# A change to a kernel

A Trainium2 kernel in raw Bass. Each change is traced through the code before it is run; then its result is given, and at the end why.

## The inputs

From the reference program:

~~~python
kernel_name = 'mk_gnn_preln_d4_gnn_r8_5c631a'
~~~

The reference program's inputs, by name, type and shape:

~~~text
x: float32 [12500, 64]
src: int32 [200000]
dst: int32 [200000]
edge_attr_64: float32 [200000, 64]
edge_weight: float32 [200000]
edge_weight_n2: float32 [200000]
L0_gnn_msg_W1: float32 [192, 64]
L0_gnn_msg_b1: float32 [64]
L0_gnn_msg_W2: float32 [64, 64]
L0_gnn_msg_b2: float32 [64]
L0_gnn_upd_W1: float32 [128, 64]
L0_gnn_upd_b1: float32 [64]
L0_gnn_upd_W2: float32 [64, 64]
L0_gnn_upd_b2: float32 [64]
L1_gnn_W: float32 [64, 64]
L1_gnn_b: float32 [64]
L1_gnn_deg_coeff: float32 [2]
L1_gnn_coeff_param: float32 [3]
L1_gnn_scale_param: float32 [1]
L2_gnn_W1_l: float32 [64, 64]
L2_gnn_b1_l: float32 [64]
L2_gnn_W1_r: float32 [64, 64]
L2_gnn_W2_l: float32 [64, 64]
L2_gnn_b2_l: float32 [64]
L2_gnn_W2_r: float32 [64, 64]
L3_gnn_attn_w: float32 [128, 1]
L3_gnn_lin_w: float32 [64, 128]
L3_gnn_lin_b: float32 [64]
~~~

## The kernel

This version passes the check below. Parts that the changes do not touch are left out, as marked.

~~~python
from contextlib import ExitStack
import concourse.bass as bass
from concourse import mybir
P = 128
D = 64
TPC = 8
CE = P * TPC
U = 8
LEAD = 4
HOTS = 4
KEPT = (2, 6)
KRING = 6
EARLY = (2, 3)
GT = 10
XG = 42
NEG = -1.0e30
BIG = 1.0e30
TOP = 96
SB = 256
TG = 30
# ... lines 21 to 23 left out
JP = TG // 2
# ... lines 25 to 33 left out
        self.sem, self.before = sem, 0
    def at(self, g):
        return self.before + g + 1
def gnn_kernel(nc, a, out):
    N, E = a["x"].shape[0], a["src"].shape[0]
    def loop(eng, start, end):
        return nc.Fori(start, end, engines=bass.OrderedEngineSet([eng.engine]), hint_back_edge=True)
    C = -(-E // CE)
    NG = -(-(N + P) // (2 * P * GT)) * 2
    NT = NG * GT
    NPAD = NT * P
# ... lines 45 to 49 left out
    NGR = -(-E // GE)
    NSB = -(-N // SB)
    TWICE_G = NGR * GE - E
    assert NGR % 2 and NSB % 2 and NSB // 2 == 24 and E >= GE
    with ExitStack() as ctx:
        def sb(name, shape, dt=F32):
            return ctx.enter_context(nc.sbuf_tensor(name, shape, dt))
        def sem(name):
            return ctx.enter_context(nc.semaphore(name))
# ... lines 59 to 73 left out
        soft = dram("soft", (NPAD, D + 2))
        kept_chunks = [c for c in range(C - 1) if c % U in KEPT]
        kept_rows = dram("kept_rows", (len(kept_chunks), P, TPC * D))
        soft_dst = dram("soft_dst", (NPAD, 1))
        X = sb("X", [P, NT, D])
        acc = sb("acc", [P, NPAD])
# ... lines 80 to 82 left out
        base_i = sb("base_i", [1, C], I32)
        rounds_i = sb("rounds_i", [1, 1], I32)
        ident = sb("ident", [P, P])
# ... lines 86 to 88 left out
        small = sb("small", [P, 32])
# ... lines 90 to 94 left out
        rounds2_i = sb("rounds2_i", [1, 1], I32)
        rounds3_i = sb("rounds3_i", [1, 1], I32)
        rebuild3_i = sb("rebuild3_i", [1, 1], I32)
        rebuild_i = sb("rebuild_i", [1, 1], I32)
        upper = sb("upper", [P, P], BF16)
        select = sb("select", [P, 2 * TG], BF16)
        before_j = sb("before_j", [TG, TG], BF16)
        ones30 = sb("ones30", [TG, P], BF16)
# ... lines 103 to 108 stand in the diff
        w_msg2 = sb("w_msg2", [D + 1, D])
        w_msg2T = sb("w_msg2T", [D, D + 1])
        w_fold = sb("w_fold", [D + 1, D + 1])
        w_upd2 = sb("w_upd2", [D + 1, D])
        w_att = sb("w_att", [D + 1, D])
        w_r1 = sb("w_r1", [D + 1, D])
        w_l1 = sb("w_l1", [D, D])
        w_r2 = sb("w_r2", [D + 1, D])
# ... lines 117 to 122 left out
        ps = ctx.enter_context(nc.psum_tensor("ps", [P, 8, 512], F32))
# ... lines 124 to 127 left out
        def hold(eng):
            eng.sem_inc(s_held, 1)
        def bc(v, shape):
            return v.broadcast_to(shape)
# ... lines 132 to 138 left out
        def by_edge(v, lo, n):
            return v[lo:lo + n * CE].rearrange("(c p j) -> p c j", p=P, j=TPC)
        s_z = sem("zeroed")
        with nc.Block() as block:
            W1, U1 = a["L0_gnn_msg_W1"], a["L0_gnn_upd_W1"]
            loads += [
                (X[:, 0:FULL, :], a["x"][0:FULL * P].rearrange("(t p) d -> p t d", p=P)),
                (X[0:TAIL, FULL, :], a["x"][FULL * P:N]),
# ... lines 147 to 168 left out
            def _(sp):
                sp.wait_ge(s_z, 4)
# ... lines 171 to 174 left out
            def _(act):
                act.wait_ge(s_z, 4)
                with nc.allow_non_contiguous_dma("columns of small weights"):
# ... lines 178 to 182 left out
            def _(pool):
                pool.memset(ident[:], 0.0).then_inc(s_i, 1)
                pool.memset(lower[:], 1.0).then_inc(s_i, 1)
                pool.iota(iota_f[:], [[1, P]], base=0, channel_multiplier=0, allow_small_or_imprecise_dtypes=True).then_inc(s_i, 1)
                pool.iota(trash[:], [[1, 1]], base=N, channel_multiplier=1, allow_small_or_imprecise_dtypes=True).then_inc(s_i, 1)
                pool.wait_ge(s_i, 4)
                pool.affine_select(out=ident[:], in_=ident[:], compare_op=ALU.not_equal, fill=1.0, base=0,
# ... lines 190 to 206 left out
            def _(dve):
                dve.memset(X[:, FULL:NT, :], 0.0).then_inc(s_z, 1)
                dve.memset(w_in[D:D + 1, 0:D], 0.0).then_inc(s_z, 1)
                dve.memset(w_own[D:D + 1, D:D + 2], 0.0).then_inc(s_z, 1)
                dve.memset(w_edge[:], 0.0).then_inc(s_z, 1)
                dve.memset(w_hm[:], 0.0).then_inc(s_z, 1)
                dve.memset(w_fold[:, D:D + 1], 0.0).then_inc(s_z, 1)
                dve.wait_ge(s_z, 6)
                dve.memset(w_hm[D:D + 1, D:D + 1], 1.0).then_inc(s_z, 1)
                dve.memset(w_fold[D:D + 1, D:D + 1], 1.0).then_inc(s_z, 1)
# ... lines 217 to 227 stand in the diff
        outs = [0, 0]
        keepN = keep[:].rearrange("p (t d) -> p t d", d=D)
        psT = ps[0:D, 0:3, :].rearrange("p b q -> p (b q)")
        SPAN, PB = 66, 7
        parts = [(b, PB * b, min(PB, GT - PB * b)) for b in range(-(-GT // PB))]
        FIRST, SECOND = 3, 5
        def tiles_of(b, n, lo, hi):
            return ps[:, b, 0:n * SPAN].rearrange("p (t m) -> p t m", m=SPAN)[:, :, lo:hi]
        def each(v, n=GT):
            return v.rearrange("p (t o) -> p t o", o=1).broadcast_to([P, n, D])
# ... lines 238 to 250 left out
        def phase(name, take, plan, rows, early=None, counting=None):
            with ExitStack() as scratch:
                used = []
                def pair(n, shape):
                    return [scratch.enter_context(nc.sbuf_tensor(f"{name}_{n}{k}", shape, F32)) for k in range(2)]
# ... lines 256 to 258 left out
                zN, zT, rN = (pair("zN", [P, GT, D]), pair("zT", [D + 1, GT * P]), pair("rN", [P, GT, D + 1])) if take == "msg" else (None,) * 3
                tN = pair("tN", [P, GT, D]) if take in (None, "sage1", "sage2", "soft") else None
                tS = pair("tS", [P, GT, 1])
                rest = rN if take == "msg" else xc
# ... lines 263 to 278 left out
                def store(k):
                    table, buf, cols, step, _ = rows[k]
                    def f(sp, g, s, turn):
                        after(sp, step, g)
                        hold(sp)
                        with nc.allow_non_contiguous_dma("a column of scores"):
                            sp.dma_start(node_rows(table, g), group_of(T, g)[:, :, 0:cols] if buf == "T" else src_of[buf][s][:, :, 0:cols]).then_inc(out_sem[k][s], 16)
# ... lines 286 to 530 left out
                if take in ("prop", "sage1", "sage2"):
                    @block.gpsimd
                    def _(pool):
                        for g in range(NG):
                            nodes = slice(g * (GT * P), (g + 1) * (GT * P))
                            if take != "prop":
                                after(pool, "sums", g)
                            done(pool.memset(acc[0:TOP, nodes], 0.0), "zeroed")
                            if take == "sage2":
                                done(pool.memset(acc[TOP:TOP + 1, nodes], NEG), "no_max")
            for k in range(len(rows)):
# ... lines 542 to 546 left out
        gathered = [sem(f"gathered{k}") for k in range(U)]
# ... lines 548 to 551 left out
        def zero_records():
            half = REC0 + 3300
            with nc.Block() as block:
                @block.vector
                def _(dve):
                    dve.memset(acc[:, REC0:half], 0.0).then_inc(s_acc0, 1)
                @block.gpsimd
                def _(pool):
                    pool.memset(acc[:, half:REC1], 0.0).then_inc(s_acc0, 1)
                    pool.memset(acc[:, DST0:DST1], 0.0).then_inc(s_acc0, 1)
        def move_bases(dve, to_start):
            if to_start:
                dve.tensor_copy(base_bc[:], base0[:]).then_inc(s_next, 1)
            else:
                dve.tensor_scalar(base_bc[:], base_bc[:], float(P), float(N), ALU.add, ALU.min).then_inc(s_next, 1)
            dve.drain()
# ... lines 568 to 574 stand in the diff
                kept_in = {h: scope.enter_context(nc.semaphore(f"{name}_kept{h}")) for h in kept}
                def buf(n, shape, dt=F32, k=2):
                    return [scope.enter_context(nc.sbuf_tensor(f"{name}_{n}{i}", shape, dt)) for i in range(k)]
# ... lines 578 to 584 stand in the diff
                    B[n] = buf(n, shape, dt, k)
                load_inc = 16 * ((win_table is not None) + edges)
                with nc.Block() as block:
                    @block.vector
                    def _(dve):
                        if "msg" in B:
                            for m in B["msg"]:
                                dve.memset(m[:, :, D:D + 1], 1.0).then_inc(s_const, 1)
                            n_const[0] += len(B["msg"])
                            dve.wait_ge(s_const, n_const[0])
                        move_bases(dve, True)
                rounds = nc.values_load(rounds_i[0:1, 0:1], min_val=1, max_val=NT)
                with nc.Fori(0, rounds) as r:
                    def at(c, back=0):
                        return c + (1 + U - back)
                    def chunks(eng, *stages):
                        def iteration(i, k, hi):
                            for lag, body in stages:
                                s = k - lag
                                if s < hi and not (isinstance(i, int) and i * U + s < 0):
                                    body((i * U) + s, s % U, i + (s // U + 1), isinstance(i, int) and i * U + s == C - 1)
                        for k in range(U):
                            iteration(0, k, U)
                        with loop(eng, 1, C // U) as i:
                            for k in range(U):
                                iteration(i, k, U)
                        for k in range(C % U + max(lag for lag, _ in stages)):
                            iteration(C // U, k, C % U)
                    def wait_gather(eng, h, turn):
                        if h in kept:
# ... lines 615 to 617 left out
                    def wait_loads(eng, h, turn):
                        eng.wait_ge(loaded[h % 2], turn * (U // 2 * load_inc) + (h // 2 + 1 - U // 2) * load_inc)
                    K = dict(S=S, B=B, at=at, rows_user=rows_user, oh_user=oh_user, wait_gather=wait_gather, wait_loads=wait_loads, chunks=chunks)
                    def run(eng, key):
                        chunks(eng, *[(lag, lambda c, h, turn, last, f=f: f(K, eng, c, h, turn)) for lag, f in programs[key]])
                    def gather(eng, c, h, turn):
                        if h in kept:
                            return
                        eng.wait_ge(S[rows_user], at(c, U))
                        eng.wait_ge(S["idx"], at(c))
                        hold(eng)
                        for j in range(TPC):
                            if j and j % 2 == 0:
                                user, back = paces[j // 2 - 1]
                                if not (isinstance(c, int) and at(c, back) <= 0):
                                    eng.wait_ge(S[user], at(c, back))
                                    hold(eng)
                            gather_tile(eng, h, j)
                    def gather_tile(eng, h, j):
                        eng.indirect_dma_start(B["G"][h][:, j, :], None, src_table, bass.IndirectOffsetOnAxis(
                            ap=B["idx"][h][:, j:j + 1], axis=0)).then_inc(gathered[h], 16)
                    with nc.Block() as block:
                        if load_inc:
                            @block.sync
                            def _(sp):
                                def body(c, h, turn, last):
                                    b = h % 2
                                    if win_table is not None:
                                        first = sp.value_load(base_i[0:1, bass.ds(c, 1)], min_val=0, max_val=N)
# ... lines 647 to 653 stand in the diff
                                        lo = E - CE if last else c * CE
                                        rows = a["edge_attr_64"][bass.ds(lo, CE), :].rearrange("(p j) d -> p j d", j=TPC)
                                        sp.dma_start(B["edge"][b][:], rows).then_inc(loaded[b], 16)
                                def load_kept(c, h, turn, last):
                                    if h in kept:
                                        sp.wait_ge(S[rows_user], at(c, U))
                                        hold(sp)
                                        q = (turn + -1) * len(kept) + kept.index(h)
                                        sp.dma_start(B["G"][h][:].rearrange("p j d -> p (j d)"), kept_rows[bass.ds(q, 1)].rearrange("o p n -> p (o n)")).then_inc(kept_in[h], 16)
# ... lines 663 to 667 left out
                        def _(dve):
                            for s in S.values():
                                dve.sem_inc(s, U)
                            run(dve, "dve")
                            dve.wait_ge(S[last_stage], at(C - 1))
# ... lines 673 to 679 left out
                    with nc.Block() as block:
                        @block.gpsimd
                        def _(eng):
                            landed = [(k not in kept) * (C // U + (k < C % U)) * (16 * TPC) for k in range(U)]
# ... lines 684 to 688 left out
                        def _(sp):
                            for s in [*S.values(), *loaded, *kept_in.values(), s_held]:
# ... lines 691 to 693 left out
        def wide(v, m):
            return v.rearrange("p (j o) -> p j o", o=1).broadcast_to([P, TPC, m])
        iota_all = iota_f[:].rearrange("p (o n) -> p o n", o=1).broadcast_to([P, TPC, P])
        banks = lambda b: ps[:, b:b + 2, :].rearrange("p b q -> p (b q)").rearrange("p (j n) -> p j n", n=P)
        def one_hot(K, dve, c, h, turn):
            S, B, at, b = K["S"], K["B"], K["at"], h % 2
            dve.tensor_scalar(B["drel"][b][:], cols_of(dstf, c), base_bc[:, bass.ds(c, 1)], None, ALU.subtract).then_inc(S["drel"], 1)
            dve.wait_ge(S[K["oh_user"]], at(c, HOTS))
            dve.wait_ge(S["drel"], at(c))
            dve.tensor_tensor(B["OH"][h % HOTS][:], iota_all, wide(B["drel"][b][:], P), ALU.is_equal).then_inc(S["oh"], 1)
        def copy_indices(K, act, c, h, turn):
            S, B, at = K["S"], K["B"], K["at"]
            act.wait_ge(S[K["rows_user"]], at(c, U))
            hold(act)
            act.activation(B["idx"][h][:], cols_of(srci, c), ACT.Copy).then_inc(S["idx"], 1)
        def turn_one_hot(K, pe, c, h, turn):
            S, B, at, b = K["S"], K["B"], K["at"], h % 2
            pe.wait_ge(S["oh"], at(c))
            pe.wait_ge(S["oht"], at(c, 1))
            for j in range(TPC):
                ins = pe.transpose(banks(0)[:, j, :], B["OH"][h % HOTS][:, j, :], ident[:])
            ins.then_inc(S["oh_turned"], 1)
        def take_one_hot(K, act, c, h, turn, user):
            S, B, at, b = K["S"], K["B"], K["at"], h % 2
            act.wait_ge(S["oh_turned"], at(c))
            act.wait_ge(S[user], at(c, 2))
            act.activation(B["OHT"][b][:], banks(0), ACT.Copy).then_inc(S["oht"], 1)
        def sum_by_node(K, pe, rows, m, c, h):
            S, B, at = K["S"], K["B"], K["at"]
            pe.wait_ge(S["acc"], at(c, 2))
            for j in range(TPC):
                ins = pe.matmul(ps[0:m, 6 + h % 2, 0:P], rows(j), B["OH"][h % HOTS][:, j, :], start=(j == 0), stop=(j == TPC - 1))
            ins.then_inc(S["sums"], 1)
        def add_sums(K, dve, m, c, h):
            S, at = K["S"], K["at"]
            first = dve.value_load(base_i[0:1, bass.ds(c, 1)], min_val=0, max_val=N)
            dve.wait_ge(S["sums"], at(c))
            dve.wait_ge(S["acc"], at(c, 1))
            w = acc[0:m, bass.ds(first, P)]
            dve.tensor_tensor(w, w, ps[0:m, 6 + h % 2, 0:P], ALU.add).then_inc(S["acc"], 1)
        def msg_dve_split(K, dve, c, h, turn):
# ... lines 735 to 738 left out
            dve.tensor_copy(hi, B["win"][b][:]).then_inc(S["wp_hi"], 1)
            dve.wait_ge(S["wp_hi"], at(c))
            dve.tensor_tensor(B["wrest"][b][:], B["win"][b][:], hi, ALU.subtract).then_inc(S["wp_rest"], 1)
# ... lines 742 to 744 left out
            dve.tensor_tensor(lo, B["wrest"][b][:], mid, ALU.subtract).then_inc(S["wp_lo"], 1)
        def msg_dve(K, dve, c, h, turn):
            S, B, at, b = K["S"], K["B"], K["at"], h % 2
            dve.wait_ge(S["pre"], at(c))
            dve.wait_ge(S["sums"], at(c, 2))
            K["wait_gather"](dve, h, turn)
            dve.tensor_tensor(B["msg"][b][:, :, 0:D], ps[:, 4 + b, :].rearrange("p (j d) -> p j d", d=D), B["G"][h][:], ALU.add).then_inc(S["summed"], 1)
        def msg_dve_add(K, dve, c, h, turn):
            add_sums(K, dve, D + 1, c, h)
        def msg_act_prep(K, act, c, h, turn):
# ... lines 755 to 757 left out
            act.activation(B["edgeT"][b][:], banks(2)[:, 0:TPC // 2, :], ACT.Copy).then_inc(S["edgeT"], 1)
        def msg_act(K, act, c, h, turn):
            S, B, at, b = K["S"], K["B"], K["at"], h % 2
            act.wait_ge(S["summed"], at(c))
            act.activation(B["msg"][b][:, :, 0:D], B["msg"][b][:, :, 0:D], ACT.Relu).then_inc(S["msg"], 1)
# ... lines 763 to 771 left out
        def msg_pe(K, pe, c, h, turn):
            S, B, at, b = K["S"], K["B"], K["at"], h % 2
            pe.wait_ge(S["edgeT"], at(c))
            pe.wait_ge(S["oht"], at(c))
# ... lines 776 to 784 left out
        def msg_pe_sum(K, pe, c, h, turn):
            S, B, at, b = K["S"], K["B"], K["at"], h % 2
            pe.wait_ge(S["msg"], at(c))
# ... lines 788 to 811 left out
        def group_setup():
            with ExitStack() as scope:
                def buf(n, shape, dt=F32):
                    return scope.enter_context(nc.sbuf_tensor("g_" + n, shape, dt))
                src_i, dst_i, ew, ew2, dst = g_src_i, g_dst_i, g_ew, g_ew2, g_dst
                src, blk, part, soft_p = (buf(n, [P, NGR, TG]) for n in ("src", "blk", "part", "softplus"))
# ... lines 818 to 820 left out
                with nc.Block() as block:
# ... lines 822 to 829 left out
                    def _(dve):
# ... lines 831 to 833 left out
                        dve.scalar_tensor_tensor(soft_p[:], ew2, -1.0, ew2, ALU.mult, ALU.min).then_inc(plus, 1)
# ... lines 835 to 837 left out
                        dve.tensor_scalar(part[:], src[:], 1.0 / SB, 0.5 / SB - 0.5, ALU.mult, ALU.add).then_inc(made, 1)
                        dve.wait_ge(made, 3)
                        dve.tensor_scalar(blk[:], part[:], ROUND, ROUND, ALU.add, ALU.subtract).then_inc(made, 1)
# ... lines 841 to 844 left out
                        dve.tensor_scalar(recs[:, :, 1, :], part[:], 1.0, None, ALU.add).then_inc(made, 1)
# ... lines 846 to 854 left out
                        dve.tensor_tensor(ew, ew, part[:], ALU.mult).then_inc(weighed, 1)
# ... lines 856 to 862 left out
                        dve.tensor_tensor(recs[:, :, 4, :], ew, recs[:, :, 3, :], ALU.subtract).then_inc(weighed, 1)
# ... lines 864 to 882 left out
                    def _(act):
                        act.wait_ge(plus, 1)
                        act.activation(soft_p[:], soft_p[:], ACT.Exp).then_inc(plus, 1)
                        act.wait_ge(plus, 2)
                        act.activation(soft_p[:], soft_p[:], ACT.Ln, bias=small[:, 1:2]).then_inc(plus, 1)
# ... lines 888 to 905 left out
        def clear_beside(pool):
            for lo, hi in ((0, REC0), (REC1 + TPC * D, KEPT0), (KEPT0 + 3 * TPC * D, DST0), (DST1 + 2 * TPC * D, NPAD)):
                pool.memset(acc[:, lo:hi], 0.0).then_inc(s_acc0, 1)
        def finish_kept(pool):
# ... lines 910 to 914 left out
            pool.memset(acc[:, REC1:REC1 + TPC * D], 0.0).then_inc(s_acc0, 1)
            pool.memset(acc[:, DST1:DST1 + 2 * TPC * D], 0.0).then_inc(s_acc0, 1)
            pool.memset(acc[:, KEPT0:KEPT0 + 3 * TPC * D], 0.0).then_inc(s_acc0, 1)
            pool.inc_swdge_sem(gathered[0:KRING], [n * (16 * TPC) for n in count], mode="sub")
        def build_slots(name, groups, depth, final):
            with ExitStack() as scope:
# ... lines 921 to 923 left out
                loaded = [scope.enter_context(nc.semaphore(f"{name}_loaded{k}")) for k in range(depth)]
                left = [scope.enter_context(nc.semaphore(f"{name}_left{k}")) for k in range(depth)]
                def buf(n, shape, dt=F32, k=depth):
                    return [scope.enter_context(nc.sbuf_tensor(f"{name}_{n}{i}", shape, dt)) for i in range(k)]
# ... lines 928 to 932 left out
                oh, carry, totS = buf("oh", [P, JP, NSB, 2], BF16), buf("carry", [TG, JP, NSB, 2], BF16), buf("totS", [TG, NSB, 2], BF16)
# ... lines 934 to 936 left out
                cols, ids, rows = buf("cols", [P, 2, NSB]), buf("ids", [P, 2 * NSB], BF16), buf("rows", [2 * NSB, P], BF16)
# ... lines 938 to 941 left out
                def at(g, back=0):
                    return g + (1 + depth - back)
# ... lines 944 to 961 left out
                def sp_body(sp, g, b, turn):
                    sp.wait_ge(S["fields"], at(g, depth))
                    hold(sp)
                    sp.dma_start(recb[b][:].rearrange("p k j -> p (k j)"), rec_b[bass.ds(g, 1)].rearrange("o p n -> p (o n)")).then_inc(loaded[b], 16)
                    sp.dma_start(recf[b][:], rec_f[bass.ds(g, 1)].rearrange("o p n -> p (o n)")).then_inc(loaded[b], 16)
                def sp_store(sp, g, b, turn):
                    sp.wait_ge(S["rows"], at(g))
                    sp.wait_ge(S["base"], at(g))
                    hold(sp)
                    sp.dma_start(srow[bass.ds(g, 1)].rearrange("o (s n) -> (o s) n", n=P), rows[b][0:NSB, :]).then_inc(left[b], 16)
                    sp.dma_start(pair_rows[:, 0, bass.ds(g * P, P)], rows[b][0:NSB, :]).then_inc(left[b], 16)
                    sp.dma_start(pair_rows[:, 1, bass.ds(g * P, P)], rows[b][NSB:2 * NSB, :]).then_inc(left[b], 16)
                    sp.dma_start(dcol[bass.ds(g, 1)].rearrange("o p n -> p (o n)"), cols[b][:, 0, :]).then_inc(left[b], 16)
                    sp.dma_start(bcol[:, bass.ds(g * NSB, NSB)], cols[b][:, 1, :]).then_inc(left[b], 16)
                def dve_body(dve, g, b, turn):
# ... lines 977 to 981 left out
                    else:
                        field, target = lambda k: recb[b][:, k, :], recf[b][:]
                        dve.wait_ge(loaded[b], (turn + 1) * 32)
                    dve.tensor_tensor(oh[b][:], iota_s[:], over_s(field(0), NSB), ALU.is_equal).then_inc(S["oh"], 1)
                    dve.tensor_scalar(dlo[b][:], target, gbase[:, bass.ds(g, 1)], -1.0, ALU.subtract, ALU.subtract).then_inc(S["dlo"], 1)
                    dve.tensor_scalar(t[b][:, 0, :], target, gbase[:, bass.ds(g, 1)], SB / 2 - 0.5, ALU.subtract, ALU.subtract).then_inc(S["off"], 1)
                    dve.wait_ge(S["routed"], at(g, depth))
                    dve.wait_ge(S["oh"], at(g))
# ... lines 990 to 993 left out
                    dve.tensor_tensor(carry[b][:], over_j(totS[b][:]), over_s(before_j[:], NSB), ALU.mult).then_inc(S["carry"], 1)
# ... lines 995 to 998 left out
                    dve.tensor_tensor(t[b][:, 1, :], t[b][:, 0, :], t[b][:, 0, :], ALU.mult).then_inc(S["inside"], 1)
                    dve.wait_ge(S["cnt"], at(g))
                    dve.tensor_tensor(flat(prod[b][:]).rearrange("p (k n) -> p k n", n=NB), ps[:, 1:4, 0:NB], flat(oh[b][:]).rearrange("p (k n) -> p k n", n=NB),
                                      ALU.mult).then_inc(S["prod"], 1)
# ... lines 1003 to 1006 left out
                    dve.tensor_scalar(t[b][:, 3, :], t[b][:, 2, :], gstate[:, 2:3], -1.0, ALU.subtract, ALU.subtract).then_inc(S["late"], 1)
# ... lines 1008 to 1176 left out
        STEPS, BATCH, RING = NSB // 2 + 1, 5, 5
# ... lines 1178 to 1181 left out
        def att_slots():
            with ExitStack() as scope:
# ... lines 1184 to 1194 left out
                with nc.Fori(0, rounds) as r:
                    with ExitStack() as inner:
                        def buf(n, shape, dt=F32, k=2):
                            return [inner.enter_context(nc.sbuf_tensor(f"att_{n}{i}", shape, dt)) for i in range(k)]
                        near = acc[:, 0:WIN // 2].bitcast(BF16).rearrange("p (g h k d) -> p g h k d", g=NGR, h=2, k=3)
                        left = acc[:, WIN // 2:NPAD]
                        RW = 2 * PC * P
                        rows = [left[:, k * (RW // 2):(k + 1) * (RW // 2)].bitcast(BF16).rearrange("p (f n) -> p f n", f=2) for k in range(2)]
# ... lines 1203 to 1210 left out
                        def sp_load(sp, i, s):
# ... lines 1212 to 1215 left out
                            if isinstance(i, int) and i == 0 and s < QS:
                                for g in range(q * PC, q * PC + m):
                                    first = sp.value_load(gbase_i[0:1, g:g + 1], min_val=0, max_val=N)
# ... lines 1219 to 1257 left out
                        def dve_v(dve, i, s):
# ... lines 1259 to 1262 left out
                            dve.tensor_tensor(V[s % 4][:, 0:m, :], C_[s % 4][:, 0:m, 0:D], w, ALU.mult).then_inc(S["v"], 1)
                        def dve_rest(dve, i, s):
# ... lines 1265 to 1267 left out
                            dve.tensor_tensor(v, v, Vp[s % 4][:, 0:m, 0:D], ALU.subtract).then_inc(S["rest"], 1)
                        def dve_lo(dve, i, s):
                            b, q, n, m = place(i, s)
                            dve.wait_ge(S["mid"], n + 1)
                            dve.tensor_tensor(Vp[s % 4][:, 0:m, 2 * D:3 * D], V[s % 4][:, 0:m, :], Vp[s % 4][:, 0:m, D:2 * D], ALU.subtract).then_inc(S["lo"], 1)
# ... lines 1273 to 1284 left out
                        def dve_dot(dve, i, s):
# ... lines 1286 to 1290 left out
                            dve.tensor_tensor(prod[:, 0:m, :], ps[:, s % 2, 0:m * W65].rearrange("p (c d) -> p c d", d=W65), C_[s % 4][:, 0:m, :], ALU.mult).then_inc(S["prod"], 1)
# ... lines 1292 to 1295 left out
                        def dve_weight(dve, i, s):
# ... lines 1297 to 1305 left out
                            dve.tensor_tensor(t[:, 3, 0:w], t[:, 1, 0:w], t[:, 2, 0:w], ALU.mult).then_inc(S["sim"], 1)
                            dve.wait_ge(S["sim"], p + 1)
                            dve.scalar_tensor_tensor(t[:, 4, 0:w], t[:, 3, 0:w], 0.0, mine[:, 0, :], ALU.max, ALU.mult).then_inc(S["pos"], 1)
                            dve.scalar_tensor_tensor(t[:, 5, 0:w], t[:, 3, 0:w], 0.0, mine[:, 1, :], ALU.min, ALU.mult).then_inc(S["neg"], 1)
# ... lines 1310 to 1391 left out
        def slot_sums(name):
            with ExitStack() as scope:
# ... lines 1394 to 1408 left out
                with nc.Fori(0, rounds) as r:
                    with ExitStack() as inner:
                        def buf(n, shape, dt=F32, k=2):
                            return [inner.enter_context(nc.sbuf_tensor(f"{name}_{n}{i}", shape, dt)) for i in range(k)]
                        rows, ohT = buf("rows", [P, 2 * BATCH * P], BF16, RING), buf("ohT", [P, 2, 2 * BATCH * P], BF16)
# ... lines 1414 to 1416 left out
                        G, red = buf("G", [P, 2, 3 * D], BF16, RING), buf("red", [P, 2, D])
# ... lines 1418 to 1420 left out
                        def sp_load(sp, i, s):
# ... lines 1422 to 1426 left out
                            if q % BATCH == 0:
# ... lines 1428 to 1430 left out
                                sp.dma_start(rows[ring][:, 0:w], srow[bass.ds(g, 1), 2 * q * P:2 * q * P + w].broadcast_to([P, w])).then_inc(rows_in[ring], 16)
# ... lines 1432 to 1454 left out
                        def dve_add(dve, i, s):
# ... lines 1456 to 1458 left out
                            first = dve.value_load(gbase_i[0:1, bass.ds(g, 1)], min_val=0, max_val=N)
# ... lines 1460 to 1470 left out
                        def dve_chunk(dve, i, s):
# ... lines 1472 to 1475 left out
                            dve.tensor_scalar(chunk_off[k][:], chunk_dst[:, bass.ds(n, 1), :].rearrange("p o j -> p (o j)"), base_bc[:, bass.ds(n + (C - XG), 1)], None, ALU.subtract).then_inc(S["coff"], 1)
# ... lines 1477 to 1480 left out
                        def dve_chunk_add(dve, i, s):
# ... lines 1482 to 1484 left out
                            first = dve.value_load(base_i[0:1, bass.ds(n + (C - XG), 1)], min_val=0, max_val=N)
# ... lines 1486 to 1504 left out
                        def act_take(act, i, s):
# ... lines 1506 to 1508 left out
                            act.activation(G[s % RING][:, 0:m, :], ps[:, s % RING, 0:m * 3 * D].rearrange("p (c n) -> p c n", c=m), ACT.Copy).then_inc(S["taken"], 1)
# ... lines 1510 to 1532 left out
                        def pe_turn(pe, i, s):
# ... lines 1534 to 1539 left out
                            hold(pe)
                            for half in range(2):
                                ins = pe.transpose(ps[0:D, 7, half * P:(half + 1) * P], red[s // STEPS][:, half, :], ident[:])
                            ins.then_inc(S["turned"], 1)
                        with nc.Block() as block:
                            @block.sync
                            def _(sp):
                                with nc.allow_non_contiguous_dma("rows for every partition"):
# ... lines 1548 to 1571 left out
                                for s in [*S.values(), *rows_in, *cols_in, s_held]:
                                    sp.sem_clear(s)
                    build_slots(name + "_next", rebuild, 1, False)
        def soft_act_prep(K, act, c, h, turn):
            S, B, at, b = K["S"], K["B"], K["at"], h % 2
            act.wait_ge(S["oh_turned"], at(c))
            act.wait_ge(S["top"], at(c, 2))
            act.activation(B["pen"][b][:], banks(0), ACT.Identity, bias=small[:, 8:9], scale=BIG)
            act.wait_ge(S["spread"], at(c, 2))
# ... lines 1581 to 1647 stand in the diff
            sp2 = ps[:, 4, 0:2 * TPC].rearrange("p (j k) -> p k j", k=2)
            K["wait_gather"](dve, h, turn)
            dve.wait_ge(S["spread"], at(c))
            dve.tensor_tensor(e[:, 0], G[:, :, D + 1], sp2[:, 0], ALU.add).then_inc(S["e1"], 1)
            dve.wait_ge(S["e1"], at(c))
            dve.scalar_tensor_tensor(e[:, 1], e[:, 0], 0.01, e[:, 0], ALU.mult, ALU.max).then_inc(S["e2"], 1)
            dve.wait_ge(S["e2"], at(c))
            dve.tensor_tensor(e[:, 2], e[:, 1], sp2[:, 1], ALU.subtract).then_inc(S["e3"], 1)
            dve.wait_ge(S["e3"], at(c))
            dve.tensor_scalar(e[:, 3], e[:, 2], 0.0, None, ALU.min).then_inc(S["e4"], 1)
        def soft_dve_msg(K, dve, c, h, turn):
            S, B, at, b = K["S"], K["B"], K["at"], h % 2
            dve.wait_ge(S["ex"], at(c))
            dve.wait_ge(S["sums"], at(c, 2))
            dve.tensor_tensor(B["msg"][b][:], B["G"][h][:, :, 0:D + 1], wide(B["e"][b][:, 4], D + 1), ALU.mult).then_inc(S["msg"], 1)
        def soft_dve_add(K, dve, c, h, turn):
            S, B, at, b = K["S"], K["B"], K["at"], h % 2
            first = dve.value_load(base_i[0:1, bass.ds(c, 1)], min_val=0, max_val=N)
# ... lines 1666 to 1681 stand in the diff
                sp.dma_start(dst, src).then_inc(ld_index, 16)
        counts = ExitStack()
        count_s = counts.enter_context(nc.sbuf_tensor("count_s", [P, JP, NSB, 2], BF16))
        count_slot = counts.enter_context(nc.sbuf_tensor("count_slot", [P, JP, P, 2], BF16))
        s_counted = sem("counted")
        def count_tiles(pool):
            pool.iota(count_s[:], [[0, JP], [1, NSB], [0, 2]], base=0, channel_multiplier=0, allow_small_or_imprecise_dtypes=True).then_inc(s_counted, 1)
            pool.iota(count_slot[:], [[0, JP], [1, P], [0, 2]], base=1, channel_multiplier=0, allow_small_or_imprecise_dtypes=True).then_inc(s_counted, 1)
# ... lines 1690 to 1694 left out
        work = acc[:, 4 * C * TPC:]
# ... lines 1696 to 1700 left out
        with nc.Block() as block:
# ... lines 1702 to 1716 left out
            def _(dve):
# ... lines 1718 to 1724 left out
                dve.scalar_tensor_tensor(coef[:, 7:8], coef[:, 6:7], -1.0, coef[:, 6:7], ALU.mult, ALU.min).then_inc(c_v, 1)
                dve.tensor_reduce(coef[:, 8:9], coef[:, 2:5], AX, ALU.max).then_inc(c_v, 1)
                dve.wait_ge(c_v, 6)
                dve.tensor_scalar(coef[:, 2:5], coef[:, 2:5], coef[:, 8:9], None, ALU.subtract).then_inc(c_v, 1)
# ... lines 1729 to 1734 left out
                dve.tensor_scalar(coef[:, 10:13], coef[:, 10:13], coef[:, 9:10], coef[:, 6:7], ALU.mult, ALU.mult).then_inc(c_v, 1)
# ... lines 1736 to 1750 left out
                dve.tensor_tensor(hi_bc, hi_bc, base_bc[:], ALU.subtract).then_inc(c_v, 1)
                dve.tensor_copy(base0[:], base_bc[:])
                dve.tensor_copy(base_i[:], base_bc[0:1, :]).then_inc(c_v, 1)
                dve.wait_ge(c_v, 26)
                dve.tensor_reduce(small[:, 6:7], hi_bc, AX, ALU.max).then_inc(c_v, 1)
                dve.tensor_scalar(lim, iota_f[:, 0:NT], float(P), None, ALU.mult).then_inc(c_v, 1)
                dve.wait_ge(c_v, 28)
                dve.tensor_scalar(lim, lim, small[:, 6:7], None, ALU.is_le).then_inc(c_v, 1)
                dve.wait_ge(c_v, 29)
                dve.tensor_reduce(small[:, 7:8], lim, AX, ALU.add).then_inc(c_v, 1)
                dve.wait_ge(c_v, 30)
                dve.tensor_copy(rounds_i[:], small[0:1, 7:8]).then_inc(c_v, 1)
                dve.wait_ge(c_v, 31)
            @block.scalar
            def _(act):
                act.wait_ge(c_v, 7)
                act.activation(coef[:, 10:13], coef[:, 2:5], ACT.Exp).then_inc(c_a, 1)
                act.activation(coef[:, 7:8], coef[:, 7:8], ACT.Exp).then_inc(c_a, 1)
                act.wait_ge(c_a, 2)
                act.activation(coef[:, 7:8], coef[:, 7:8], ACT.Ln, bias=small[:, 1:2]).then_inc(c_a, 1)
            @block.tensor
            def _(pe):
# ... lines 1773 to 1777 left out
                pe.transpose(ps[0:D, 6, 0:D], w_lin[:, D:2 * D], ident[0:D, 0:D]).then_inc(c_p, 1)
# ... lines 1779 to 1787 left out
        edge_pass("msg", "drel oh idx oh_turned oht edge_turned edgeT wp_hi wp_rest wp_mid wp_lo pre summed msg sums acc", msg_src, D,
# ... lines 1789 to 1792 left out
                  rows_user="summed", win_user="wp_rest", win_table=msg_dst, wcols=D, edges=True, oht=BF16, kept=KEPT,
                  paces=(("sums", U), ("oh_turned", U - 3), ("pre", U - 2)))
# ... lines 1795 to 1797 left out
        phase("after_msg", "msg", {"v": [(4, "rest"), (2, "xc"), (1, "z"), (2, "var"), (2, "h"), (3, "wh"), (1, "x_msg"), (3, "norm2"), (4, "lo")],
                                   "a": [(2, "square"), (2, "std"), (0, "sums"), (2, "hT"), (1, "zT"), (4, "mid"), (3, "wh_square"), (3, "norm"), (3, "hi")],
# ... lines 1800 to 1806 left out
        first_edge = XG * GE - (C - XG) * CE
        whole, part = first_edge // CE, first_edge % CE // TPC
        assert XG % 2 == 0 and 0 <= first_edge and whole < XG and part % 32 == 0
        s_chunks, s_masked = sem("chunk_columns"), sem("chunks_masked")
        with nc.Block() as block:
# ... lines 1812 to 1817 left out
            def _(dve):
                dve.tensor_copy(chunk_iota[:], iota_f[:].rearrange("p (o n t) -> p o n t", o=1, t=1).broadcast_to([P, TPC // 2, P, 2])).then_inc(s_masked, 1)
# ... lines 1820 to 1822 left out
                if part:
                    dve.memset(chunk_dst[0:part, whole, :], -4.0 * P).then_inc(s_masked, 1)
# ... lines 1825 to 1829 left out
        phase("after_sage1", "sage1", {"v": [(1, "mean"), (2, "rest"), (2, "own"), (2, "lo")], "a": [(0, "sums"), (1, "hi"), (2, "mid"), (1, "hT")],
# ... lines 1831 to 1837 left out
        again = sem("edge_columns_again")
        with nc.Block() as block:
            @block.sync
            def _(sp):
                sp.dma_start(dstf[:].rearrange("p c j -> p (c j)"), dst_kept[:]).then_inc(again, 16)
                sp.dma_start(srci[:].rearrange("p c j -> p (c j)"), src_kept[:]).then_inc(again, 16)
                sp.wait_ge(again, 32)
        phase("after_sage2", "sage2", {"v": [(1, "mean"), (2, "xc"), (2, "var"), (3, "scores"), (2, "h")],
# ... lines 1846 to 1860 stand in the diff
        with nc.Block() as block:
            @block.sync
            def _(sp):
                sp.dma_start(out[0:FULL * P].rearrange("(t p) d -> p t d", p=P), X[:, 0:FULL, :]).then_inc(s_out, 16)
                sp.dma_start(out[FULL * P:N], X[0:TAIL, FULL, :]).then_inc(s_out, 16)
                sp.wait_ge(s_out, 32)
def kernel(**inputs):
    import numpy as _np
# ... lines 1869 to 1881 left out
~~~

## The check

Each version is built for the chip and then run in the instruction-level simulator with its race detector on. The run must end, and the outputs must be finite and agree with the reference within bounds. A version can fail by a data race, a semaphore race, a deadlock, NaN or inf, wrong values, a read of memory that it has not written, or a refusal by the build. The simulator fills memory that was never written with NaN and refuses most reads of bytes that still belong to an earlier tile.

## Change 1, to the kernel above

~~~diff
--- before.py
+++ after.py
@@ -103,6 +103,7 @@
         ident_b = sb("ident_b", [P, P], BF16)
         iota256 = sb("iota256", [P, SB], BF16)
         iota_p1 = sb("iota_p1", [P, 2])
+        ones65 = sb("ones65", [1, D + 1])
         w_in = sb("w_in", [D + 1, 3 * D])
         w_edge = sb("w_edge", [2 * D, 2 * D])
         w_upd1 = sb("w_upd1", [D, D])
@@ -217,11 +218,12 @@
                 dve.memset(small[:, 0:1], 1.0e-5).then_inc(s_z, 1)
                 dve.memset(small[:, 1:2], 1.0).then_inc(s_z, 1)
                 dve.memset(small[:, 8:9], -BIG).then_inc(s_z, 1)
+                dve.memset(ones65[:], 1.0).then_inc(s_z, 1)
                 dve.wait_ge(s_i, 6)
                 dve.tensor_copy(ident_b[:], ident[:]).then_inc(s_z, 1)
                 dve.memset(gstate[:], 0.0).then_inc(s_z, 1)
                 dve.memset(cmax[:], 0.0).then_inc(s_z, 1)
-                dve.wait_ge(s_z, 14)
+                dve.wait_ge(s_z, 15)
         steps = {}
         s_ones = sem("ones_row")
         out_sem = [[sem(f"rows_out{k}_{s}") for s in range(2)] for k in range(2)]
@@ -568,7 +570,7 @@
             dve.tensor_copy(base_i[:], base_bc[0:1, :]).then_inc(s_next, 1)
             dve.drain()
         def edge_pass(name, stages, src_table, cols, bufs, programs, rows_user, oh_user="sums", win_user="pre",
-                      last_stage="acc", win_table=None, wcols=0, edges=False, oht=F32, kept=(), paces=()):
+                      last_stage="acc", win_table=None, wcols=0, wroom=0, edges=False, oht=F32, kept=(), paces=()):
             with ExitStack() as scope:
                 S = {n: scope.enter_context(nc.semaphore(f"{name}_{n}")) for n in stages.split()}
                 loaded = [scope.enter_context(nc.semaphore(f"{name}_loaded{k}")) for k in range(2)]
@@ -578,7 +580,7 @@
                 B = {"G": buf("G", [P, TPC, cols], k=U), "idx": buf("idx", [P, TPC], I32, k=U),
                      "OH": buf("OH", [P, TPC, P], k=HOTS), "drel": buf("drel", [P, TPC])}
                 if win_table is not None:
-                    B["win"], B["OHT"] = buf("win", [P, wcols]), buf("OHT", [P, TPC, P], oht)
+                    B["win"], B["OHT"] = buf("win", [P, wcols + wroom]), buf("OHT", [P, TPC, P], oht)
                 if edges:
                     B["edge"] = buf("edge", [P, TPC, D])
                 for n, shape, dt, k in bufs:
@@ -647,7 +649,7 @@
                                         sp.wait_ge(S[win_user], at(c, 2))
                                         hold(sp)
                                         with nc.allow_non_contiguous_dma("a window's column"):
-                                            sp.dma_start(B["win"][b][:], win_table[bass.ds(first, P), 0:wcols]).then_inc(loaded[b], 16)
+                                            sp.dma_start(B["win"][b][:, 0:wcols], win_table[bass.ds(first, P), 0:wcols]).then_inc(loaded[b], 16)
                                     if edges:
                                         sp.wait_ge(S["edge_turned"], at(c, 2))
                                         hold(sp)
@@ -1581,67 +1583,68 @@
             act.activation(B["OHT"][b][:], banks(0), ACT.Copy).then_inc(S["oht"], 1)
         def soft_act_ratio(K, act, c, h, turn):
             S, B, at, b = K["S"], K["B"], K["at"], h % 2
-            act.wait_ge(S["em"], at(c))
-            act.activation(B["Q"][b][:, 0:TOP], B["q"][b][:, 7:8].broadcast_to([P, TOP]), ACT.Exp).then_inc(S["ratio"], 1)
+            act.wait_ge(S["less"], at(c))
+            act.activation(B["ab"][b][:], B["ab"][b][:], ACT.Exp).then_inc(S["ratio"], 1)
         def soft_act_ex(K, act, c, h, turn):
             S, B, at, b = K["S"], K["B"], K["at"], h % 2
             act.wait_ge(S["e4"], at(c))
             act.activation(B["e"][b][:, 4], B["e"][b][:, 3], ACT.Exp).then_inc(S["ex"], 1)
         def soft_pe_spread(K, pe, c, h, turn):
             S, B, at, b = K["S"], K["B"], K["at"], h % 2
-            pe.wait_ge(S["em"], at(c))
+            pe.wait_ge(S["peak"], at(c))
             pe.wait_ge(S["oht"], at(c))
             pe.wait_ge(S["e3"], at(c, 1))
             for j in range(TPC):
-                ins = pe.matmul(ps[:, 4, 2 * j:2 * j + 2], B["OHT"][b][:, j, :], B["em"][b][:], start=True, stop=True)
+                ins = pe.matmul(ps[:, 4, 2 * j:2 * j + 2], B["OHT"][b][:, j, :], B["win"][b][:], start=True, stop=True)
             ins.then_inc(S["spread"], 1)
+        def soft_pe_peaks(K, pe, c, h, turn):
+            S, B, at, b = K["S"], K["B"], K["at"], h % 2
+            pe.wait_ge(S["peak"], at(c))
+            pe.wait_ge(S["top_row"], at(c, 2))
+            pe.matmul(ps[0:TOP + 1, 5, b * P:(b + 1) * P], B["win"][b][:, 1:2].broadcast_to([P, TOP + 1]), ident[:], start=True, stop=True).then_inc(S["peaks"], 1)
         def soft_pe_scores(K, pe, c, h, turn):
             S, B, at, b = K["S"], K["B"], K["at"], h % 2
             K["wait_gather"](pe, h, turn)
             pe.wait_ge(S["top"], at(c, 1))
             for j in range(TPC):
-                pe.transpose(banks(2)[:, j, :], B["G"][h][:, j, D + 1:D + 2].broadcast_to([P, P]), ident[:])
-            pe.wait_ge(S["mrow"], at(c))
-            pe.wait_ge(S["top_row"], at(c, 1))
-            pe.matmul(ps[:, 5, 2 * P:2 * P + 1], B["mrow"][b][:], small[0:1, 1:2], start=True, stop=True).then_inc(S["old"], 1)
-        def soft_pe_rows(K, pe, c, h, turn):
+                ins = pe.transpose(banks(2)[:, j, :], B["G"][h][:, j, D + 1:D + 2].broadcast_to([P, P]), ident[:])
+            ins.then_inc(S["scores"], 1)
+        def ratios(b):
+            return ps[0:D + 1, 4 + b, 2 * P:4 * P]
+        def soft_pe_ratio(K, pe, c, h, turn):
             S, B, at, b = K["S"], K["B"], K["at"], h % 2
             pe.wait_ge(S["ratio"], at(c))
-            pe.wait_ge(S["scaled"], at(c, 2))
-            pe.matmul(ps[0:TOP + 1, 5, b * P:(b + 1) * P], B["Q"][b][:], ident[:], start=True, stop=True).then_inc(S["rows"], 1)
+            pe.wait_ge(S["part"], at(c, 2))
+            pe.matmul(ratios(b), ones65[:], B["ab"][b][:], start=True, stop=True).then_inc(S["rows"], 1)
         def soft_pe_sum(K, pe, c, h, turn):
             pe.wait_ge(K["S"]["msg"], K["at"](c))
             sum_by_node(K, pe, lambda j: K["B"]["msg"][h % 2][:, j, :], D + 1, c, h)
-        def soft_dve_old(K, dve, c, h, turn):
-            S, B, at, b = K["S"], K["B"], K["at"], h % 2
-            first = dve.value_load(base_i[0:1, bass.ds(c, 1)], min_val=0, max_val=N)
-            dve.wait_ge(S["top_row"], at(c, 1))
-            dve.wait_ge(S["old"], at(c, 2))
-            hold(dve)
-            dve.tensor_copy(B["mrow"][b][:], acc[TOP:TOP + 1, bass.ds(first, P)]).then_inc(S["mrow"], 1)
         def soft_dve_top(K, dve, c, h, turn):
             S, B, at, b = K["S"], K["B"], K["at"], h % 2
-            q, em, t_dst = B["q"][b], B["em"][b], B["win"][b]
-            dve.wait_ge(S["old"], at(c))
+            q, win = B["q"][b], B["win"][b]
+            dve.wait_ge(S["scores"], at(c))
             dve.wait_ge(S["oht"], at(c))
             hold(dve)
             dve.tensor_tensor_reduce(B["junk"][0][:], two_banks(2), B["pen"][b].rearrange("p j n -> p (j n)"), 1.0, NEG, ALU.add, ALU.max,
-                                     q[:, 2:3]).then_inc(S["top"], 1)
-            dve.tensor_copy(q[:, 0:1], ps[:, 5, 2 * P:2 * P + 1])
+                                     q[:, 0:1]).then_inc(S["top"], 1)
+            K["wait_loads"](dve, h, turn)
             dve.wait_ge(S["top"], at(c))
-            dve.tensor_tensor(q[:, 1:2], ps[:, 5, 2 * P:2 * P + 1], q[:, 2:3], ALU.max).then_inc(S["new"], 1)
-            K["wait_loads"](dve, h, turn)
-            dve.wait_ge(S["new"], at(c))
+            dve.tensor_tensor(q[:, 1:2], q[:, 0:1], win[:, 0:1], ALU.add).then_inc(S["u"], 1)
+            dve.wait_ge(S["u"], at(c))
+            dve.scalar_tensor_tensor(win[:, 1:2], q[:, 1:2], 0.01, q[:, 1:2], ALU.mult, ALU.max).then_inc(S["peak"], 1)
+        def soft_dve_row(K, dve, c, h, turn):
+            S, B, at, b = K["S"], K["B"], K["at"], h % 2
+            first = dve.value_load(base_i[0:1, bass.ds(c, 1)], min_val=0, max_val=N)
+            best, peaks = acc[TOP:TOP + 1, bass.ds(first, P)], ps[TOP:TOP + 1, 5, b * P:(b + 1) * P]
+            dve.wait_ge(S["peaks"], at(c))
+            dve.wait_ge(S["top_row"], at(c, 1))
+            hold(dve)
+            dve.tensor_tensor(B["apart"][b][:], best, peaks, ALU.subtract).then_inc(S["apart"], 1)
+            dve.tensor_tensor(best, best, peaks, ALU.max).then_inc(S["top_row"], 1)
+            dve.wait_ge(S["apart"], at(c))
             dve.wait_ge(S["rows"], at(c, 2))
-            dve.tensor_copy(B["Q"][b][:, TOP:TOP + 1], q[:, 1:2])
-            dve.tensor_scalar(q[:, 3:5], q[:, 0:2], t_dst[:, 0:1], None, ALU.add).then_inc(S["u"], 1)
-            dve.wait_ge(S["u"], at(c))
-            dve.scalar_tensor_tensor(q[:, 5:7], q[:, 3:5], 0.01, q[:, 3:5], ALU.mult, ALU.max).then_inc(S["l"], 1)
-            dve.wait_ge(S["l"], at(c))
-            dve.wait_ge(S["spread"], at(c, 2))
-            dve.tensor_tensor(q[:, 7:8], q[:, 5:6], q[:, 6:7], ALU.subtract)
-            dve.tensor_copy(em[:, 0:1], t_dst[:, 0:1])
-            dve.tensor_copy(em[:, 1:2], q[:, 6:7]).then_inc(S["em"], 1)
+            dve.tensor_scalar(B["ab"][b][0:1, 0:P], B["apart"][b][:], 0.0, None, ALU.min)
+            dve.tensor_scalar(B["ab"][b][0:1, P:2 * P], B["apart"][b][:], -1.0, 0.0, ALU.mult, ALU.min).then_inc(S["less"], 1)
         def soft_dve_score(K, dve, c, h, turn):
             S, B, at, b = K["S"], K["B"], K["at"], h % 2
             e, G = B["e"][b], B["G"][h]
@@ -1666,16 +1669,14 @@
             w = acc[0:D + 1, bass.ds(first, P)]
             dve.wait_ge(S["rows"], at(c))
             dve.wait_ge(S["acc"], at(c, 1))
-            dve.tensor_tensor(w, w, ps[0:D + 1, 5, b * P:(b + 1) * P], ALU.mult).then_inc(S["scaled"], 1)
+            dve.tensor_tensor(w, w, ratios(b)[:, 0:P], ALU.mult).then_inc(S["scaled"], 1)
+            dve.tensor_copy(B["by"][b][:], ratios(b)[:, P:2 * P]).then_inc(S["by"], 1)
             dve.wait_ge(S["sums"], at(c))
+            dve.wait_ge(S["by"], at(c))
+            dve.tensor_tensor(B["by"][b][:], B["by"][b][:], ps[0:D + 1, 6 + b, 0:P], ALU.mult).then_inc(S["part"], 1)
             dve.wait_ge(S["scaled"], at(c))
-            dve.tensor_tensor(w, w, ps[0:D + 1, 6 + b, 0:P], ALU.add).then_inc(S["acc"], 1)
-        def soft_dve_row(K, dve, c, h, turn):
-            S, B, at, b = K["S"], K["B"], K["at"], h % 2
-            first = dve.value_load(base_i[0:1, bass.ds(c, 1)], min_val=0, max_val=N)
-            dve.wait_ge(S["rows"], at(c))
-            hold(dve)
-            dve.tensor_copy(acc[TOP:TOP + 1, bass.ds(first, P)], ps[TOP:TOP + 1, 5, b * P:(b + 1) * P]).then_inc(S["top_row"], 1)
+            dve.wait_ge(S["part"], at(c))
+            dve.tensor_tensor(w, w, B["by"][b][:], ALU.add).then_inc(S["acc"], 1)
         two_banks = lambda b: ps[:, b:b + 2, :].rearrange("p b q -> p (b q)")
         def load_indices(sp):
             for dst, src in index_loads:
@@ -1846,15 +1847,14 @@
                                        "a": [(0, "sums"), (2, "square"), (2, "std"), (2, "hT")],
                                        "p": [(1, "mean"), (3, "own"), (2, "turned")]},
               [(soft, "hN", D + 2, "row", 3), (soft_dst, "tS", 1, "row", 3)])
-        edge_pass("soft", "drel oh idx oh_turned oht mrow old top new u l em ratio spread rows e1 e2 e3 e4 ex msg scaled top_row sums acc",
+        edge_pass("soft", "drel oh idx oh_turned oht scores top u peak peaks apart top_row less ratio rows spread e1 e2 e3 e4 ex msg scaled by part sums acc",
                   soft, D + 2,
-                  [("msg", [P, TPC, D + 1], F32, 2), ("q", [P, 8], F32, 2), ("e", [P, 5, TPC], F32, 2), ("em", [P, 2], F32, 2),
-                   ("mrow", [1, P], F32, 2), ("Q", [P, TOP + 1], F32, 2), ("pen", [P, TPC, P], F32, 2), ("junk", [P, CE], F32, 1)],
-                  {"dve": [(LEAD + 1, soft_dve_old), (LEAD, one_hot), (LEAD + 2, soft_dve_score), (LEAD + 1, soft_dve_top), (LEAD + 2, soft_dve_msg),
-                           (LEAD + 3, soft_dve_add), (LEAD + 1, soft_dve_row)],
-                   "act": [(0, copy_indices), (LEAD + 2, soft_act_ex), (LEAD, soft_act_prep), (LEAD + 1, soft_act_ratio)],
-                   "pe": [(LEAD + 2, soft_pe_spread), (LEAD + 1, soft_pe_scores), (LEAD, turn_one_hot), (LEAD + 3, soft_pe_sum), (LEAD + 1, soft_pe_rows)]},
-                  rows_user="msg", win_user="em", win_table=soft_dst, wcols=1, paces=(("spread", U - 2), ("oh_turned", U - 4), ("sums", U - 1)))
+                  [("msg", [P, TPC, D + 1], F32, 2), ("q", [P, 2], F32, 2), ("e", [P, 5, TPC], F32, 2), ("apart", [1, P], F32, 2),
+                   ("ab", [1, 2 * P], F32, 2), ("by", [D + 1, P], F32, 2), ("pen", [P, TPC, P], F32, 2), ("junk", [P, CE], F32, 1)],
+                  {"dve": [(LEAD, one_hot), (LEAD + 2, soft_dve_score), (LEAD + 1, soft_dve_top), (LEAD + 2, soft_dve_row), (LEAD + 2, soft_dve_msg), (LEAD + 3, soft_dve_add)],
+                   "act": [(0, copy_indices), (LEAD + 2, soft_act_ex), (LEAD, soft_act_prep), (LEAD + 2, soft_act_ratio)],
+                   "pe": [(LEAD + 2, soft_pe_spread), (LEAD + 2, soft_pe_peaks), (LEAD + 1, soft_pe_scores), (LEAD, turn_one_hot), (LEAD + 3, soft_pe_ratio), (LEAD + 3, soft_pe_sum)]},
+                  rows_user="msg", win_user="peaks", win_table=soft_dst, wcols=1, wroom=1, paces=(("spread", U - 2), ("oh_turned", U - 4), ("sums", U - 1)))
         edge_cols.close()
         phase("leave", "soft", {"v": [(1, "soft")], "a": [(0, "sums")], "p": [(1, "mean")]}, [])
         s_out = sem("out")
~~~

### Trace

1. Diff inventory, in order.
   - `ones65` [1, 65] is added, with its memset on `s_z`; the final wait goes from 14 to 15.
   - `edge_pass` gains `wroom`; `win` becomes [P, wcols + wroom], and its DMA writes `[:, 0:wcols]`.
   - `soft_act_ratio` now exponentiates `ab` in place after `less`.
   - `soft_pe_spread` reads `win`, in bank 4, columns 0..15.
   - `soft_pe_peaks` writes bank 5, columns b*128 to b*128+127, 97 partitions.
   - `soft_pe_scores` loses the `old` matmul.
   - `soft_pe_ratio` writes `ratios(b)`: bank 4+b, columns 256..511, 65 partitions.
   - `soft_dve_old` goes; `soft_dve_top` and `soft_dve_row` are rewritten.
   - `soft_dve_add` gains `by` and `part`.
   - Stage list, buffers, program lags and `win_user` change.

2. `ones65`: the memset is on Vector and counted, so 14 + 1 = 15 matches the new wait. Earlier waits (`s_z` at 4 and 6) precede it in the queue, and their first six increments are unchanged. The matmul has K = 1, M = 65, N = 256 in fp32: 1 KiB inside one 2 KiB bank. Legal.

3. `win` column 1: who writes it before `spread` reads it? `soft_dve_top` writes `win[:, 1:2]` with `.then_inc(S["peak"], 1)`, and both `spread` and `peaks` wait `peak` at c. Column 0 arrives by DMA, and `wait_loads` precedes `u`. Reuse: the DMA for c+2 waits `peaks` at c. `spread(c)` stands before `peaks(c)` on PE, and the Trainium skill states that matmuls complete in program order. Closed for both columns.

4. Numbers. An absent node has a top near -1e30, and `0.01*u` gives a peak near -1e28. `best` starts at -1e30, so the old factor is exp(about -1e30) = 0 on a zero accumulator, and `best` becomes about -1e28. A later real peak p gives old factor 0 and new factor exp(min(p-best,0) through the -1 multiply) = 1. With `best` real and no edge in the chunk the factors are 1 and 0. No inf, no NaN; zero one-hot entries times -1e28 give zero. The rescaling is the usual running maximum.

5. Schedule, for deadlock. In iteration k, Vector runs one_hot(k-4), score(k-6), top(k-5), row(k-6), msg(k-6), add(k-7). PE runs spread(k-6), peaks(k-6), scores(k-5), turn(k-4), ratio(k-7), sum(k-7). ACT runs idx(k), ex(k-6), prep(k-4), ratio(k-6).
   At k = 20: spread(14) needs peak(14), from Vector's iteration 19, and e3(13). score(14) needs spread(14). top(15) needs scores(15), which follows peaks(14), needing peak(14) and top_row(12). row(14) needs peaks(14) and rows(12), from PE iteration 19. add(13) needs rows(13), which needs ACT's ratio(13) from iteration 19. one_hot(16) needs sums(12), from PE iteration 19. No cycle. At the start each semaphore holds U = 8, so `at(0, 2)` = 7 passes; the last trips drain in the same order.

6. `ab`, `apart`, `by`. `ab[b]` is rewritten for c after `rows` at c-2, so PE has read it. The first `tensor_scalar` on `ab` carries no increment, but it stands before the one that increments `less` on the same FIFO engine. `by` is read in place after a wait on `by`, and the final add waits `part` and `scaled`. The `apart` subtract reads `best` before the in-place max. `sums` bank 6+b is rewritten only after `acc` at c-2, which follows `part`. Each Vector instruction has at most one PSUM input. Closed.

7. Bank 5 before and after. The removed `old` matmul waited `top_row` at(c, 1), so no PE write to bank 5 could meet Vector's row read of the preceding chunk. Now `soft_pe_peaks` waits `peak` at c and `top_row` at(c, 2). Can peaks(15) run while row(14) reads bank 5? peak(15) is incremented in Vector's iteration 20 by top(15), which stands before row(14). On PE, between peaks(14) and peaks(15) stand scores(15) (needs top(14)), turn(16) (needs oh(16), Vector iteration 20, first), ratio(13), sum(13) (needs msg(13), iteration 19), and spread(15) (needs e3(14), before row(14)). None of them waits for `apart` or `top_row` of 14. So peaks(15) writes bank 5, columns 128..255, including partition 96, while Vector may read partition 96, columns 0..127, of that bank. Different columns, same bank and quadrant.

8. Bank 4, the same question. ratio(14), b = 0, writes bank 4 columns 256..511 on partitions 0..64. It waits `ratio` at 14 (ACT, after row(14) in iteration 20) and `part` at 12. In PE iteration 21 it follows spread(15), which writes bank 4 columns 0..15. score(15) then reads `sp2`, bank 4, for e1 and e3. Does ratio(14) wait for e3(15)? Ahead of it are peaks(15), scores(16) (needs top(15)), turn(17) (needs oh(17), which Vector issues before score(15)). No wait on e1 or e3 of 15 lies there. Conversely, spread(15) waits e3(14), while odd chunks put their ratios in bank 5, so add(13) reads bank 5 next to peaks(15). Bank 5 is thus exposed twice.

9. Does the column split close it? The Trainium skill's PSUM page says a TensorE write and a VectorE read in one bank × quadrant collide even at disjoint columns, and that semaphores must guard by bank × quadrant. The columns therefore do not close it. The removed version's single chain (`old` after `top_row`, `rows` after `em` and `scaled`) kept bank 5 serial; the new lags overlap chunks.

10. Weighing. Values, deadlock, initialisation and legality close. What remains is unordered access in banks 4 and 5 by PE writes and Vector reads, open on every middle chunk. The forecast is a PSUM bank conflict reported as a data race; doubt remains on whether timing makes the accesses meet.

Verdict before the run: it fails with a data race (chance of passing: 33 in 100).

### Result

The version failed with a data race.

~~~text
PsumBankConflict: PSUM bank conflict (core 0): DVE READ(ps) and the earlier PE WRITE(ps) both use PSUM bank 5, partitions 96-127, and nothing orders them: the earlier instruction is PE instruction #75190 and engine DVE is only synchronized with PE instructions through #75173.
Prior Instruction I-30720 :  PE Matmult wait:S[soft_top_row]>=8 out=[dt.float32@ps_set+2688:[[4096, 97], [1, 128]]] in=[dt.float32@ident_set:[[128, 128], [1, 128]], dt.float32@soft_win1_set+1:[[2, 128], [0, 97]]] start_tensor_calc=True stop_tensor_calc=True tile_size=(128, 128) tile_position=(0, 0)  update:S[soft_peaks]++1
Current Instruction I-28753 : DVE TensorTensor out=[dt.float32@soft_apart0_set:[[128, 1], [1, 128]]] in=[dt.float32@acc_set:R[DVE_tmp_28758][[12800, 1], [1, 128]], dt.float32@ps_set+395776:[[4096, 1], [1, 128]]] op=AluOpType.subtract  update:S[soft_apart]++1
~~~

## Trying a fix

Steps 7 to 9 found it. `ps_set+2688` is `peaks`(1), bank 5 column 128; its `soft_top_row>=8` is met by the seed. `ps_set+395776` is `row`(0), partition 96, column 0. Bank 5 needs a one-chunk wait; the ratios need banks 6 and 7, read after `sums`.

~~~diff
--- before.py
+++ after.py
@@ -1601,5 +1601,5 @@
             S, B, at, b = K["S"], K["B"], K["at"], h % 2
             pe.wait_ge(S["peak"], at(c))
-            pe.wait_ge(S["top_row"], at(c, 2))
+            pe.wait_ge(S["top_row"], at(c, 1))
             pe.matmul(ps[0:TOP + 1, 5, b * P:(b + 1) * P], B["win"][b][:, 1:2].broadcast_to([P, TOP + 1]), ident[:], start=True, stop=True).then_inc(S["peaks"], 1)
         def soft_pe_scores(K, pe, c, h, turn):
@@ -1611,5 +1611,5 @@
             ins.then_inc(S["scores"], 1)
         def ratios(b):
-            return ps[0:D + 1, 4 + b, 2 * P:4 * P]
+            return ps[0:D + 1, 6 + b, 2 * P:4 * P]
         def soft_pe_ratio(K, pe, c, h, turn):
             S, B, at, b = K["S"], K["B"], K["at"], h % 2
@@ -1669,8 +1669,8 @@
             w = acc[0:D + 1, bass.ds(first, P)]
             dve.wait_ge(S["rows"], at(c))
+            dve.wait_ge(S["sums"], at(c))
             dve.wait_ge(S["acc"], at(c, 1))
             dve.tensor_tensor(w, w, ratios(b)[:, 0:P], ALU.mult).then_inc(S["scaled"], 1)
             dve.tensor_copy(B["by"][b][:], ratios(b)[:, P:2 * P]).then_inc(S["by"], 1)
-            dve.wait_ge(S["sums"], at(c))
             dve.wait_ge(S["by"], at(c))
             dve.tensor_tensor(B["by"][b][:], B["by"][b][:], ps[0:D + 1, 6 + b, 0:P], ALU.mult).then_inc(S["part"], 1)
~~~

Bank 4 now holds only `spread`, serial through `e3`; bank 5 only `peaks`, serial through `top_row`. Banks 6 and 7 are read after `sums` at c and rewritten after `part` at c-2. The columns are disjoint and `sums` clears bits, not ratio data. `peaks` waits for a row of the preceding iteration, so no cycle appears. A hidden fault elsewhere remains the main risk. Chance of passing: 86 in 100.

The patched version passed the check.

In the run the check reported no missing order. The patched version was not run on a chip. The patch cures the fault and keeps the new rescaling and lags. It gives up the overlap of `peaks` with the preceding chunk's `soft_dve_row`, and the scaling of `acc` before `sums` is complete. The one run tested all three edits together, so the need for the ratio move was not shown separately.

## Why change 1 failed

The Trainium skill's PSUM page has TensorE writes and VectorE reads guarded by bank × quadrant, not by column. Before the change, `old` waited for the preceding chunk's `top_row`, `soft_dve_top` waited for `old`, and the `rows` matmul waited for `ratio`, which follows `em`, and for `scaled` two chunks back. Together with the readers' own waits for `rows`, these kept bank 5 serial. In change 1 `soft_pe_peaks` waits for `top_row` only two chunks back, so nothing orders its write against the read by `soft_dve_row` for the preceding chunk. By that page a chip would be harmed wherever the two accesses overlap: an error and wrong read data. Not run on a chip.

The trace in hindsight. The forecast was right. Step 7 decided it with the reported pair of stages, at chunks 15 and 14 where the message has 1 and 0, and step 9 applied the right rule.

False, step 2: "Earlier waits (`s_z` at 4 and 6) precede it in the queue". The waits at 4 are `sp.wait_ge(s_z, 4)` and `act.wait_ge(s_z, 4)`, on other queues; only the 6 is Vector's. The finding stands, because the first six increments come earlier on Vector.

Step 8's two further exposures, ratio(14) against score(15) in bank 4 and peaks(15) against add(13) in bank 5, follow from the code but no message names them; the patched version lacks both. Step 10's doubt about timing is settled: the checker needs only missing order.

To carry over. When a change re-lags stages that share a PSUM bank between two engines, check that their accesses to one bank × quadrant are ordered, in either direction, by a direct wait or through a chain of waits. Include accesses to other columns, such as the neighbouring chunk's half.
